# Prologue of the conditioned transformer block: QKV weight split by column pieces, and the first modulation coefficients formed on the Activation engine

A Trainium2 kernel in raw Bass, reviewed for correctness before it was run.

## The reference

~~~python
import numpy as np
import jax
import jax.numpy as jnp
def _softmax(x, axis=-1):
    return jax.nn.softmax(x, axis=axis)
def _gelu(x):
    return jax.nn.gelu(x, approximate=True)
def _silu(x):
    return jax.nn.silu(x)
def _sigmoid(x):
    return jax.nn.sigmoid(x)
def _layernorm(x, axis=-1, eps=1e-05):
    m = jnp.mean(x, axis=axis, keepdims=True)
    v = jnp.var(x, axis=axis, keepdims=True)
    return (x - m) / jnp.sqrt(v + eps)
def _scatter_add(tgt, idx, src, axis=0):
    return tgt.at[idx].add(src)
def _segment_sum(src, seg, n):
    return jax.ops.segment_sum(src, seg, n)
kernel_name = 'mk_cond_seq_d1_seqx_r2_4bd396'
def setup_inputs(seed: int=0):
    np.random.seed(seed)
    _w = jnp.asarray
    def _rec_inputs():
        import jax
        import jax.numpy as jnp
        _rk = jax.random.key(seed)
        x = -0.0002928 + 1 * jax.random.normal(jax.random.fold_in(_rk, 1), (8, 1024, 512), jnp.float32)
        _lenS = 1024 - jax.random.randint(jax.random.fold_in(_rk, 7), (8,), 0, max(1, 1024 // 4) + 1, jnp.int32)
        _lenS2 = 1024 - jax.random.randint(jax.random.fold_in(_rk, 8), (8,), 0, max(1, 1024 // 4) + 1, jnp.int32)
        cond_1024 = 0.0061147 + 1.02565 * jax.random.normal(jax.random.fold_in(_rk, 11), (8, 512), jnp.float32)
        return (x, cond_1024)
    x, cond_1024 = _rec_inputs()
    def _L0_cond_setup():
        import jax, jax.numpy as jnp
        import numpy as np
        D = 512
        H = 16
        HD = 4 * D
        B, T = (4, 512)
        EPS = 1e-05
        def _layernorm(x, g, b):
            mu = jnp.mean(x, axis=-1, keepdims=True)
            var = jnp.mean(jnp.square(x - mu), axis=-1, keepdims=True)
            return (x - mu) * jax.lax.rsqrt(var + EPS) * g + b
        def _attention(x, Wqkv, Wproj, bproj):
            b, t, c = x.shape
            hd = c // H
            qkv = (x @ Wqkv).reshape(b, t, 3, H, hd).transpose(2, 0, 3, 1, 4)
            q, k, v = (qkv[0], qkv[1], qkv[2])
            scale = hd ** (-0.5)
            scores = jnp.einsum('bhqd,bhkd->bhqk', q, k) * scale
            causal = jnp.tril(jnp.ones((t, t), bool))
            scores = jnp.where(causal, scores, -jnp.inf)
            attn = jax.nn.softmax(scores, axis=-1)
            out = jnp.einsum('bhqk,bhkd->bhqd', attn, v)
            out = out.transpose(0, 2, 1, 3).reshape(b, t, c)
            return out @ Wproj + bproj
        key = jax.random.key(seed)
        ks = jax.random.split(key, 12)
        s = 0.02
        return {'x': jax.random.normal(ks[0], (B, T, D), jnp.float32), 'condition': jax.random.normal(ks[1], (B, D), jnp.float32), 'Wqkv': jax.random.normal(ks[2], (D, 3 * D), jnp.float32) * s, 'Wproj': jax.random.normal(ks[3], (D, D), jnp.float32) * s, 'bproj': jnp.zeros((D,), jnp.float32), 'W1': jax.random.normal(ks[4], (D, HD), jnp.float32) * s, 'b1': jnp.zeros((HD,), jnp.float32), 'W2': jax.random.normal(ks[5], (HD, D), jnp.float32) * s, 'b2': jnp.zeros((D,), jnp.float32), 'g1': jnp.ones((D,), jnp.float32), 'be1': jnp.zeros((D,), jnp.float32), 'g2': jnp.ones((D,), jnp.float32), 'be2': jnp.zeros((D,), jnp.float32), 'Wada': jax.random.normal(ks[6], (D, 6 * D), jnp.float32) * s, 'bada': jax.random.normal(ks[7], (6 * D,), jnp.float32) * s}
    _L0_cond_all = _L0_cond_setup()
    _L0_cond_in = {k: v for k, v in _L0_cond_all.items() if k in ('Wqkv', 'Wproj', 'bproj', 'W1', 'b1', 'W2', 'b2', 'g1', 'be1', 'g2', 'be2', 'Wada', 'bada')}
    del _L0_cond_all
    return {'x': x, 'cond_1024': cond_1024, 'L0_cond_Wqkv': _L0_cond_in['Wqkv'], 'L0_cond_Wproj': _L0_cond_in['Wproj'], 'L0_cond_bproj': _L0_cond_in['bproj'], 'L0_cond_W1': _L0_cond_in['W1'], 'L0_cond_b1': _L0_cond_in['b1'], 'L0_cond_W2': _L0_cond_in['W2'], 'L0_cond_b2': _L0_cond_in['b2'], 'L0_cond_g1': _L0_cond_in['g1'], 'L0_cond_be1': _L0_cond_in['be1'], 'L0_cond_g2': _L0_cond_in['g2'], 'L0_cond_be2': _L0_cond_in['be2'], 'L0_cond_Wada': _L0_cond_in['Wada'], 'L0_cond_bada': _L0_cond_in['bada']}
def reference(x, cond_1024, L0_cond_Wqkv, L0_cond_Wproj, L0_cond_bproj, L0_cond_W1, L0_cond_b1, L0_cond_W2, L0_cond_b2, L0_cond_g1, L0_cond_be1, L0_cond_g2, L0_cond_be2, L0_cond_Wada, L0_cond_bada):
    import jax
    import jax.numpy as jnp
    def _L0_cond_ref(x, condition, Wqkv, Wproj, bproj, W1, b1, W2, b2, g1, be1, g2, be2, Wada, bada):
        import jax, jax.numpy as jnp
        import numpy as np
        D = 512
        H = 16
        HD = 4 * D
        B, T = (4, 512)
        EPS = 1e-05
        def _layernorm(x, g, b):
            mu = jnp.mean(x, axis=-1, keepdims=True)
            var = jnp.mean(jnp.square(x - mu), axis=-1, keepdims=True)
            return (x - mu) * jax.lax.rsqrt(var + EPS) * g + b
        def _attention(x, Wqkv, Wproj, bproj):
            b, t, c = x.shape
            hd = c // H
            qkv = (x @ Wqkv).reshape(b, t, 3, H, hd).transpose(2, 0, 3, 1, 4)
            q, k, v = (qkv[0], qkv[1], qkv[2])
            scale = hd ** (-0.5)
            scores = jnp.einsum('bhqd,bhkd->bhqk', q, k) * scale
            causal = jnp.tril(jnp.ones((t, t), bool))
            scores = jnp.where(causal, scores, -jnp.inf)
            attn = jax.nn.softmax(scores, axis=-1)
            out = jnp.einsum('bhqk,bhkd->bhqd', attn, v)
            out = out.transpose(0, 2, 1, 3).reshape(b, t, c)
            return out @ Wproj + bproj
        mod = jax.nn.silu(condition) @ Wada + bada
        sh_a, sc_a, gt_a, sh_m, sc_m, gt_m = jnp.split(mod, 6, axis=1)
        xn = _layernorm(x, g1, be1)
        xm = xn * (1.0 + sc_a[:, None, :]) + sh_a[:, None, :]
        x = x + gt_a[:, None, :] * _attention(xm, Wqkv, Wproj, bproj)
        xn = _layernorm(x, g2, be2)
        xm = xn * (1.0 + sc_m[:, None, :]) + sh_m[:, None, :]
        h = jax.nn.gelu(xm @ W1 + b1, approximate=False)
        x = x + gt_m[:, None, :] * (h @ W2 + b2)
        return x
    x = _L0_cond_ref(x, cond_1024, L0_cond_Wqkv, L0_cond_Wproj, L0_cond_bproj, L0_cond_W1, L0_cond_b1, L0_cond_W2, L0_cond_b2, L0_cond_g1, L0_cond_be1, L0_cond_g2, L0_cond_be2, L0_cond_Wada, L0_cond_bada)
    return x
_drawn_inputs = setup_inputs
def setup_inputs(seed=0):
    import zlib
    import numpy as np
    out = dict(_drawn_inputs(seed))
    spreads = {'L0_cond_bproj': (0.0, 0.281),
     'L0_cond_b1': (0.0, 0.533),
     'L0_cond_b2': (0.0, 0.32),
     'L0_cond_g1': (1.0, 0.6),
     'L0_cond_be1': (0.0, 0.8),
     'L0_cond_g2': (1.0, 0.6),
     'L0_cond_be2': (0.0, 0.8)}
    factors = {'L0_cond_Wqkv': 3.113, 'L0_cond_Wproj': 3.082, 'L0_cond_bada': 8.0}
    for name, (base, spread) in spreads.items():
        noise = np.random.default_rng([zlib.crc32(name.encode()), seed]).standard_normal(out[name].shape)
        drawn = base * np.exp(spread * noise) if base else spread * noise
        out[name] = jnp.asarray(drawn.astype(out[name].dtype))
    for name, factor in factors.items():
        out[name] = (out[name] * factor).astype(out[name].dtype)
    return out
~~~

## The kernel before

This version passed the check below.

Parts that the change does not touch are left out, as marked.

~~~python
from contextlib import ExitStack
import concourse.bass as bass
from concourse import mybir
ALU = mybir.AluOpType
ACT = mybir.ActivationFunctionType
AX_X = mybir.AxisListType.X
F32 = mybir.dt.float32
F32R = mybir.dt.float32r
BF16 = mybir.dt.bfloat16
P = 128
EPS = 1e-5
MASKED = -1e30
LOWEST = -3e38
GH = 4
HALF = 512
QUART = 256
NCH = 20
SLOTS = NCH // 2
BODY_STEPS = 2 * NCH
BODY_SLOTS = 2 * SLOTS
ERING = 8
SRING = 2
XB = 512
NXR = XB // P
AHEAD = 3
A_TURNS = 4
A_NQK, A_NV = 8, 4
A_ITEMS = A_NQK + A_NV
A_MM = 12
A_SHARES = ((6, 0, 6), (2, 8, 2), (6, 0, 6), (1, 5, 1, 5), (2, 8, 2), (5, 1, 5, 1)) * 2
A_STORE_LAG = 2
LATE_END, HIGH_LATE, LOW_LATE, STORE_LATE = 5, 2, 3, 4
Q, K = 0, 1
HIGH = (1, 0)
LOW = (0, 1)
QK_RING = 4
V_RING = 4
TURN_AT, TURN_AFTER = (23, 29, 33, 35), (7, 9, 10, 11)
TURN_AFTER_ALONE = (7, 8, 9, 10)
SPLIT_AT, SPLIT_LAST_AT = {37: 0, 38: 1, 39: 2}, 0
LOAD_X_AT = (2, 3, 4, 5)
LN_STATS_AT, LN_AGGR_AT, LN_NORM_AT = (8, 10, 12, 14), 15, (17, 18, 19, 20)
MAX_AT = {1: (1, 3), 3: (1, 4), 5: (1, 5), 7: (1, 6), 9: (1, 7), 11: (1, 8)} | {15: (2, 0), 17: (2, 1), 19: (2, 2)}
MAX_ALONE_AT = {(1, 5): (0, 0), (1, 6): (0, 1), (1, 7): (0, 2), (1, 8): (0, 3), (1, 9): (0, 4), (2, 0): (0, 5),
                (2, 1): (0, 6), (2, 3): (0, 7), (2, 4): (0, 8), (2, 7): (1, 0), (2, 8): (1, 1), (2, 9): (1, 2)}
TURN_ALONE_AT, PLACE_ALONE_AT = (2, 6), (2, 8)
MOD_FORM_AT, MOD_TURN_AT = 7, 9
JOIN_AT, MAX_TURN_AT = 12, 14
PLACE_AT = {15: (1, 1), 1: (0, 0)}
LOAD_MAX_AT, LOAD_V_AT = 9, 12
O_COPY_AT = {10: (0, 0), 16: (0, 1), 0: (1, 2), 2: (1, 3)}
O_STORE_AT = {11: (0, 0), 17: (0, 1), 1: (1, 2), 3: (1, 3)}
LOAD_QK_AT = {8: 3, 14: 2, 18: 1}
LOAD_K0_AT, LOAD_Q0_AT = 2, 0
RA = 256
OUT_LAG = 3
ATT_AT, ATT_SPLIT_AT, BASE_AT = 0, 1, 4
INVERT_AT, INVERT_FIRST_AT = {5: (0,), 7: (1,), 14: (2,), 15: (3,)}, {6: (0,), 7: (1,), 14: (2,), 15: (3,)}
PROJECT_AT = (4, 5)
RESIDUAL_AT = (5, 6)
STATS_AT, RSTD_AT, NORM_AT, TURN2_AT, MODULATE2_AT, REST_AT = 7, 8, 9, {9: (0,), 10: (1,), 11: (2,), 12: (3,)}, 12, 15
ROWS_HI_AT, ROWS_LO_AT = 13, 14
TURN2_SECOND_AT, SOONER = {9: (0, 1), 10: (2,), 11: (3,)}, 1
FINISH_AT = OUT_LAG - 1
FIRST_LOAD_AT, FIRST_GATES_AT, FIRST_RELOAD_AT = 12, 20, 30
FIRST_PROJECT_AT, FIRST_RSTD_AT, FIRST_MODULATE_AT = (25, 26), 28, 37
FIRST_HIDDEN = 2
LAST_OUT = ((13, 0), (14, 0), (13, 1), (15, 0), (14, 1), (15, 1))
W2_SHIFT, W2_EARLY, W2_EARLY_AT = 4, 2, 36
PIECE_BODY = 13
PIECE_AT = {7: 0, 15: 1, 23: 2, 31: 3}
PIECE_LOW_LAG = 2
SMALL = sum(-(-n // 8) * 8 for n in (128, 64, 64, 32, 24, 8, 4, 4, 32, 64, 32, 128))
# ... lines 74 to 80 left out
MAXES = (
    (((4, 0, 0, 512),), None),
    (((5, 0, 0, 512),), None),
    (((6, 0, 0, 512),), None),
    (((0, 0, 0, 128), (2, 0, 0, 384)), slice(0, 4, 3)),
    (((1, 0, 0, 256), (5, 1, 512, 256)), slice(1, 4, 2)),
    (((7, 1, 512, 512),), slice(3, 4)),
    (((3, 0, 0, 512),), slice(3, 4)),
    (((4, 1, 512, 128), (6, 1, 512, 384)), slice(0, 4, 3)),
    (((7, 0, 0, 512),), None),
)
NMX = len(MAXES)
MASKED_PIECES = [n for n, (_, diag) in enumerate(MAXES) if diag is not None]
def placed(chunks):
    return [(*chunk, sum(c[3] for c in chunks[:n])) for n, chunk in enumerate(chunks)]
CHUNKS = score_chunks()
DIAG = [c for c, (_, kt, q0, _) in enumerate(CHUNKS) if q0 == P * kt]
DIAG_SLOTS = [i for i in range(SLOTS) if 2 * i in DIAG]
OTHER_SLOTS = [i for i in range(SLOTS) if i not in DIAG_SLOTS]
SUM_GROUPS = {True: [(0, 1, 2), (3,), (4, 5)] + [(i,) for i in range(6, SLOTS)], False: [(i,) for i in range(SLOTS)]}
HALF_ADDED = [i for g in SUM_GROUPS[True] for i in g[1:]]
HALF_ADDS = len(HALF_ADDED)
# ... lines 103 to 107 left out
SUMS_END = {with_a: [g[-1] for g in groups] for with_a, groups in SUM_GROUPS.items()}
assert all({groups[-2][-1], groups[-1][-1]} <= set(DIAG_SLOTS) and groups[-1] == (9,) for groups in SUM_GROUPS.values())
LAST_SLOT = {CHUNKS[2 * i][0]: i for i in DIAG_SLOTS}
# ... lines 111 to 128 left out
def build(nc, x, cond, Wqkv, Wproj, bproj, W1, b1, W2, b2, g1, be1, g2, be2, Wada, bada, out):
    B, T, D = x.shape
    H, HD = 16, 32
    F = W1.shape[1]
    KT = D // P
    FT = F // P
    ROWS = B * T
    QK3 = 3 * D
    SCALE = float(HD) ** -0.5
    IPB = H // GH
    NIT = B * IPB
    NU = NIT // 2
    NXB = ROWS // XB
    NA = ROWS // RA
    NR = RA // P
    KTN = T // P
# ... lines 145 to 147 left out
    qk_dram = nc.dram_tensor("qk_split", (2, IPB, P, 2, ROWS), F32, kind="Internal").ap()
    v_dram = nc.dram_tensor("values", (ROWS, D), F32, kind="Internal").ap()
    o_dram = nc.dram_tensor("attended", (D, ROWS), F32, kind="Internal").ap()
    s_dram = nc.dram_tensor("sums", (H, ROWS), F32, kind="Internal").ap()
    mod_dram = nc.dram_tensor("modulation", (6, B, D), F32, kind="Internal").ap()
    with ExitStack() as keep:
        sems = {}
        def sem(name):
            if name not in sems:
                sems[name] = keep.enter_context(nc.semaphore(name))
            return sems[name]
        def sb(stack, name, shape, dt=F32):
            return stack.enter_context(nc.sbuf_tensor(name, shape, dt))
        def sb_full_low(stack, name, shape):
            with nc.sbuf_tensor(name + "_full", shape, F32) as full:
                pass
            return full, sb(stack, name + "_l", shape, F32R)
        def psum(stack, name, shape):
            return stack.enter_context(nc.psum_tensor(name, shape, F32))
        ident = sb(keep, "ident", [P, P])
        coef = sb(keep, "coef", [P, 4, B, KT])
        b1c = sb(keep, "b1c", [P, FT])
        gb = sb(keep, "gb", [P, 4, KT])
        power = sb(keep, "power", [P, NXR])
        att = ExitStack()
# ... lines 173 to 179 left out
        with nc.sbuf_tensor("wada", [P, 6, KT, D], F32) as wada:
# ... lines 181 to 256 left out
        A_NLO = A_NQK
# ... lines 258 to 265 left out
        def w2_piece(t, n):
            return t[:, w2_at(2 * n):w2_at(2 * n) + 2, :]
        def mod_turned(n, k):
            at = mod_place(n, k // 2)[0]
            return psS[:, at // 32, k * B:(k + 1) * B]
# ... lines 271 to 295 left out
        def key_cols(kt, par):
            c = P * kt + (T if kt < 2 and par else 0)
            return slice(c, c + P)
        block = keep.enter_context(nc.Block())
        @block.sync
        def _(sp):
# ... lines 302 to 332 left out
            def o_store(u, it, n):
# ... lines 334 to 336 left out
                past(sp, "sp")
                cols = bass.ds(b * T + QUART * (3 - n), QUART)
                sp.dma_start(o_dram[bass.ds(hg * P, P), cols], o_sb[:, n % 2, 0:QUART]).then_inc(o_stored[n % 2], 16)
                sp.dma_start(s_dram[bass.ds(hg * GH, GH), cols], o_sb[0:P:HD, n % 2, QUART:2 * QUART])\
                  .then_inc(o_stored[n % 2], 16)
            def load_rows(u, ahead, p, kind, tile, cols, done):
                b, hg = group(u, ahead)
                src = qk_dram[kind, hg].rearrange("(j c) s r -> j c s r", j=GH) if isinstance(u, int) else \
                    qk_dram[kind, bass.ds(hg, 1)].rearrange("a (j c) s r -> (a j) c s r", j=GH)
                src = src[:, :, :, bass.ds(b * T + QUART * p, QUART)]
                sp.dma_start(tile[0:2 * HD, :, cols].bitcast(F32), src.rearrange("j c s r -> (c s) j r"))\
                  .then_inc(done[p], 16)
                sp.dma_start(tile[2 * HD:3 * HD, :, cols].bitcast(F32),
                             src[:, :, HIGH[kind]].rearrange("j c r -> c j r")).then_inc(done[p], 16)
            def load_k(u, ahead, p):
# ... lines 352 to 354 left out
                c = QUART * p if p or ahead % 2 == 0 else T
                load_rows(u, ahead, p, K, kst, slice(c, c + QUART), k_loaded)
            def load_q(u, ahead, p):
                wait(sp, sem("scores_ready"), u * (2 * BODY_STEPS) + (ahead - 1) * (2 * NCH) + 4 * (LAST_SLOT[p] + 1))
                past(sp, "sp")
                c = QUART * (p % 2)
                load_rows(u, ahead, p, Q, qst[:, p // 2], slice(c, c + QUART), q_loaded)
            def load_max(u, ahead):
                b, hg = group(u, ahead)
# ... lines 364 to 408 left out
            sp.wait_ge(sem("mod_stored"), 32)
            sp.wait_ge(sem("mod_turned"), 2)
            load_v(0, 0)
            for n in range(2, A_NQK):
# ... lines 413 to 544 left out
        def _(pe):
# ... lines 546 to 550 left out
            pe.wait_ge(sem("silu_ready"), 1)
            def modulation(first, end):
                for n in range(first, end):
                    pe.wait_ge(sem(f"wada_loaded{n}"), 16)
                jobs = [(n, half) for n in range(first, end) for half in range(2)] if first == 0 else \
                    [(n, None) for n in range(first, end)]
                for k in range(KT):
                    for n, half in jobs:
                        at, part, c = mod_place(n, half or 0)
                        cols = slice(0, D) if half is None else slice(256 * half, 256 * (half + 1))
                        w = cols.stop - cols.start
                        mm = pe.matmul(psT[at:at + B, part, c:c + w], sT[:, k, :], wada[:, n, k, cols],
                                       start=(k == 0), stop=(k == KT - 1), skip_group_check=True)
                mm.then_inc(sem("mod_formed"), 1)
            def mod_turn(shift, scale, ready):
                pe.wait_ge(sem("mod_ready"), ready)
                for n in (shift, scale):
                    for k in range(KT):
                        at, part, first = mod_place(n, k // 2)
                        mm = pe.transpose(mod_turned(n, k), mod[at:at + B, part, first + k % 2 * P:first + (k % 2 + 1) * P],
                                          ident[at:at + B, at:at + B])
                mm.then_inc(sem("mod_turned"), 1)
            modulation(0, 2)
            mod_turn(0, 1, 4)
            def a_turn(ia, k, alone):
# ... lines 576 to 588 left out
                mm.then_inc(sem("a_turned"), 1)
            def a_item(ia, n, first, end, alone, turns):
                bank = item_bank(n, alone)
                if first == 0:
                    if alone and ia == 0 and n < 2:
                        pe.wait_ge(sem("a_modulated"), A_TURNS - 1 + n)
# ... lines 595 to 602 left out
                    else:
                        pe.wait_ge(sem("a_copied"), ia * A_ITEMS + n)
                for q in range(first, end):
                    k = q // 3
                    if n == 0 and q % 3 == 0:
# ... lines 608 to 617 left out
                    if n == A_ITEMS - 1 and q % 3 == 2 and k < KT - 1:
                        mm.then_inc(sem("xm_freed"), 1)
                if end == A_MM and first < A_MM:
                    mm.then_inc(sem("a_formed"), 1)
            def max_item(u, ahead, n, masks):
# ... lines 623 to 627 left out
                for qt, part, k0, w, col in placed(MAXES[n][0]):
                    for h in range(GH):
                        rows = slice(HD * h, HD * (h + 1))
                        mm = pe.matmul(psS[:, h, col:col + w], qmx[rows, ahead % 2, qt * P:(qt + 1) * P],
                                       kmx[rows, ahead % 2, k0:k0 + w], start=True, stop=True,
# ... lines 633 to 644 left out
            def scores(u, s, hp, with_a):
# ... lines 646 to 651 left out
                if hp == 0 and kt % 2 == 0 and quarter == 3:
                    pe.wait_ge(k_loaded[kt // 2], (u * 2 + h + 1) * 32)
                first = 2 * s + hp
                wait(pe, sem("exp_done"), u * (2 * BODY_STEPS) + (first - 1 if with_a or first < 3 else first - 2))
                bank = score_bank(s, hp, with_a)
                for d in range(2):
# ... lines 658 to 694 left out
            def diagonal_sums(u, t):
# ... lines 696 to 700 left out
                if i in DIAG_SLOTS:
                    place, slots, _ = sum_place(h, i, with_a)
                    first = 0 if len(slots) > 1 else P
                    if first:
                        for hd in range(GH):
                            pe.matmul(psO[HD * hd:HD * (hd + 1), QUART:QUART + P], ones[:],
# ... lines 707 to 709 left out
                    for hd in range(GH):
                        mm = pe.matmul(psO[HD * hd:HD * (hd + 1), QUART + first:2 * QUART], ones[:],
                                       es[:, place, hd, 0:QUART - first], start=False, stop=True, skip_group_check=True)
                        if hd == 0 and len(slots) > 1:
                            mm.then_inc(sem("summed"), len(slots) - 1)
# ... lines 715 to 752 left out
                        max_turn(u, h + 1)
                    if piece and not between:
                        max_item(u, h + piece[0], piece[1], not with_a)
                    if turn and piece:
                        a_turn(u + AHEAD + 1, TURN_AT.index(s), False)
                    if slot:
                        t = s // 2
                        if sums and (piece or not between):
                            added_sums(u, t - 2, with_a)
                        values(u, t - 1)
                        if with_ln and s == TURN_AT[-1]:
                            a_turn(u + AHEAD + 1, A_TURNS - 1, False)
                        diagonal_sums(u, t - 1)
                    if late:
                        a_item(u + AHEAD, *at, False, with_ln)
                    if last and s in FIRST_PROJECT_AT:
                        project(0, 0, FIRST_PROJECT_AT.index(s))
            for k in range(A_TURNS):
                a_turn(0, k, True)
            for ia in range(AHEAD):
                for n in range(A_ITEMS):
                    if ia == 0 and n < 2:
                        pe.wait_ge(sem("wqkv_lo"), n + 1)
                    if ia == 0 and n == A_NQK:
                        pe.wait_ge(sem("wqkv_lo_pool"), KT)
                    a_item(ia, n, 0, A_MM, True, False)
                    if (ia, n) == (0, MOD_FORM_AT):
                        modulation(2, 6)
                    if (ia, n) == (0, MOD_TURN_AT):
                        mod_turn(3, 4, 8)
                    if (ia, n) in MAX_ALONE_AT:
                        ahead, piece = MAX_ALONE_AT[ia, n]
                        if (ahead, piece) == (0, 0):
                            pe.wait_ge(sem("coef_ready"), 2 * KT)
                        max_item(0, ahead, piece, False)
                    if (ia, n) == TURN_ALONE_AT:
                        max_turn(0, 0)
                    if n in TURN_AFTER_ALONE:
                        a_turn(ia + 1, TURN_AFTER_ALONE.index(n), True)
            pe.wait_ge(sem("kst_set"), 1)
            pe.wait_ge(sem("ones_set"), 1)
            body(0, True, True)
            for u in range(1, NU - AHEAD - 1):
# ... lines 796 to 858 left out
        def _(act):
            def load_bada(n, half):
                at, part, c = mod_place(n, half or 0)
                cols = slice(n * D, (n + 1) * D) if half is None else slice(n * D + 256 * half, n * D + 256 * (half + 1))
                act.dma_start(bada_sb[at:at + B, part, c:c + cols.stop - cols.start], bada[cols].partition_broadcast(B))\
                   .then_inc(sem(f"bada_loaded{part}"), 16)
            for n in range(2):
                for half in range(2):
                    load_bada(n, half)
            for n, v in enumerate((g1, be1, g2, be2)):
                act.dma_start(gb[:, n], v).then_inc(sem("small_loaded"), 16)
            act.wait_ge(sem("cond_turned"), 1)
            act.activation(silu[:, 0], psA[:, 0, 0:KT * B], ACT.Exp, scale=-1.0).then_inc(sem("cond_exp"), 1)
            act.dma_start(b1c[:], b1).then_inc(sem("small_loaded"), 16)
            for n in range(2, 6):
                load_bada(n, None)
            def a_modulate(ia, k, alone):
                b = ia // 2
                act.wait_ge(sem("a_turned"), ia * A_TURNS + k + 1)
                ca, cb = (coef[:, w, b, k:k + 1] if isinstance(ia, int) else
                          coef[:, w, bass.ds(b, 1), k] for w in (0, 1))
                act.activation(modulated(ia, k), psA[:, turn_bank(ia, k, alone), :].rearrange("p (r c) -> p r c", c=P),
                               ACT.Identity, scale=ca, bias=cb).then_inc(sem("a_modulated"), 1)
            def a_copy(ia, n, alone):
                if n < A_NQK:
# ... lines 884 to 891 left out
            def exps(u, s, with_a):
# ... lines 893 to 897 left out
                for hp in range(2):
                    act.wait_ge(sem("scores_ready"), (u * BODY_STEPS + s) * 2 + hp + 1)
                    act.activation(e[:, s % ERING, 2 * hp:2 * hp + 2, 0:w], score_bank(s, hp, with_a)[:, :, 0:w],
                                   ACT.Exp, scale=SCALE).then_inc(sem("exp_done"), 1)
            def o_copy(u, it, n):
                i = u * 2 + it
# ... lines 904 to 923 left out
            def modulate2(u, par):
                b = u // IPB
                act.wait_ge(sem("turned2"), 4 * u + 4)
                for k in range(KT):
                    ca, cb = (coef[:, w, b, k:k + 1] if isinstance(u, int) else
                              coef[:, w, bass.ds(b, 1), k] for w in (2, 3))
                    a = act.activation(a_full[par][:, k, :], a_full[par][:, k, :], ACT.Identity, scale=ca, bias=cb)
                a.then_inc(sem("y2_done"), 1)
            def w2_high(n):
# ... lines 933 to 939 left out
            def body(u, with_a, with_ln, after_a, pieces):
                last = isinstance(u, int) and u == NU - 1
                for s in range(BODY_STEPS):
                    h, r = divmod(s, NCH)
                    if r in O_COPY_AT:
                        back, n = O_COPY_AT[r]
                        if not (isinstance(u, int) and u == 0 and h < back):
                            o_copy(u, h - back, n)
                    exps(u, s, with_a)
                    item = ended(u, s - 1, with_a, after_a)
                    if item and item[1] >= A_NQK:
                        v_store(*item)
                    if r in PLACE_AT and not (last and h + PLACE_AT[r][0] == 2):
                        place_max(u, h + PLACE_AT[r][0], PLACE_AT[r][1])
                    if with_a and item_ended(s) is not None:
                        a_copy(u + AHEAD, item_ended(s), False)
                    if with_ln and s in TURN_AT:
                        a_modulate(u + AHEAD + 1, TURN_AT.index(s), False)
                    if s in PIECE_AT and PIECE_AT[s] < pieces:
                        piece_high(u, PIECE_AT[s])
                    if last and s == FIRST_MODULATE_AT:
                        act.wait_ge(sem("small_loaded"), 5 * 16)
                        modulate2(0, 0)
            def wqkv_high(c):
                act.wait_ge(sem(f"wqkv_loaded{c}"), 16)
                cols = slice(c * D, (c + 1) * D)
                act.activation(wqkv_h[:, :, cols], wqkv[:, :, cols], ACT.Copy).then_inc(sem("wqkv_hi"), 1)
            def a_high_alone(ia, n):
                act.wait_ge(sem("a_copied"), ia * A_ITEMS + n + 1)
                act.activation(qk_hl[:, n % QK_RING, HIGH[n % 2]].bitcast(F32R), qk_hl[:, n % QK_RING, LOW[n % 2]],
                               ACT.Copy).then_inc(sem("qk_hi"), 1)
            wqkv_high(0)
            act.wait_ge(sem("coef_ready"), KT)
            for k in range(A_TURNS):
                a_modulate(0, k, True)
            for c in (1, 2):
                wqkv_high(c)
            for ia in range(AHEAD):
                for n in range(A_ITEMS):
                    a_copy(ia, n, True)
                    if n < A_NQK:
                        a_high_alone(ia, n)
                    if n > A_NQK:
                        v_store(ia, n - 1)
                    if n in TURN_AFTER_ALONE:
                        a_modulate(ia + 1, TURN_AFTER_ALONE.index(n), True)
                    if (ia, n) == PLACE_ALONE_AT:
                        place_max(0, 0, 1)
                v_store(ia, A_ITEMS - 1)
            act.wait_ge(sem("masks_ready"), 1)
            act.activation(mask_b[:], mask_q[:, 0], ACT.Copy).then_inc(sem("products_ready"), 1)
            act.wait_ge(sem("ident_ready"), 1)
            act.activation(ident_b[:], ident[:], ACT.Copy).then_inc(sem("products_ready"), 1)
            body(0, True, True, False, 0)
            for u in range(1, NU - AHEAD - 1):
                body(u, True, True, True, 0)
            body(NU - AHEAD - 1, True, False, True, 0)
            body(NU - AHEAD, False, False, True, 4)
# ... lines 998 to 1003 left out
            def gelu(u, m):
                wait(act, sem("mlp_done"), u * FT + m - 3)
                act.wait_ge(sem("hidden_ready"), u * FT + m + 1)
                act.activation(h_full[:, m % 4, :], psH[:, m % 4, 0:RA], ACT.Gelu, bias=b1c[:, m:m + 1])\
                   .then_inc(sem("gelu_done"), 1)
            def rows(u, par, prepare):
                for m in range(FT):
                    if isinstance(u, int) and u == 0 and m % 2 == 1 and m + 1 < FT:
                        w2_high((m + 1) // 2)
                    gelu(u, m)
                    if prepare and m == MODULATE2_AT - (SOONER if isinstance(u, int) and u == 0 else 0):
                        modulate2(u + 1, 1 - par)
            for par in range(2):
                rows(par, par, True)
            with act.Fori(1, NA // 2 - 1) as uu:
                for par in range(2):
                    rows(uu * 2 + par, par, True)
            rows(NA - 2, 0, True)
            rows(NA - 1, 1, False)
        @block.vector
        def _(dve):
            dve.memset(mx[:], LOWEST).then_inc(sem("mx_set"), 1)
            dve.wait_ge(sem("cond_exp"), 1)
            dve.tensor_scalar_add(silu[:, 0], silu[:, 0], 1.0).then_inc(sem("silu_step"), 1)
            dve.wait_ge(sem("silu_step"), 1)
            dve.reciprocal(silu[:, 1], silu[:, 0]).then_inc(sem("silu_step"), 1)
            dve.wait_ge(sem("silu_step"), 2)
            dve.tensor_tensor(sT[:].rearrange("p k b -> p (k b)"), psA[:, 0, 0:KT * B], silu[:, 1], ALU.mult)\
               .then_inc(sem("silu_ready"), 1)
            def wqkv_low(c):
                dve.wait_ge(sem("wqkv_hi"), c + 1)
                cols = slice(c * D, (c + 1) * D)
                dve.tensor_tensor(wqkv_l[:, :, cols], wqkv[:, :, cols], wqkv_h[:, :, cols].bitcast(F32),
                                  ALU.subtract).then_inc(sem("wqkv_lo"), 1)
            def modulation(part, w):
                dve.wait_ge(sem(f"bada_loaded{part}"), 4 * 16)
                dve.wait_ge(sem("mod_formed"), part + 1)
                for at in range(0, P, 32):
                    dve.tensor_tensor(mod[at:at + B, part, 0:w], psT[at:at + B, part, 0:w], bada_sb[at:at + B, part, 0:w],
                                      ALU.add).then_inc(sem("mod_ready"), 1)
            def coefficients(c, shift, scale):
                dve.wait_ge(sem("mod_turned"), c + 1)
                for k in range(KT):
                    for w in range(2):
                        dve.tensor_scalar(coef[:, 2 * c + w, :, k], mod_turned(scale, k), 1.0,
                                          gb[:, 2 * c + w, k:k + 1], ALU.add, ALU.mult).then_inc(sem("coef_step"), 1)
                dve.wait_ge(sem("coef_step"), 2 * KT * (c + 1))
                for k in range(KT):
                    dve.tensor_tensor(coef[:, 2 * c + 1, :, k], coef[:, 2 * c + 1, :, k], mod_turned(shift, k), ALU.add)\
                       .then_inc(sem("coef_ready"), 1)
            def ln_stats(ia, r):
                dve.wait_ge(sem(f"x_loaded{r}"), 16 * (ia + 1))
                dve.bn_stats(stats[:, r], xin[:, r]).then_inc(sem("ln_stats"), 1)
            def ln_aggregate(ia):
                for r in range(NXR):
                    dve.wait_ge(sem("ln_stats"), ia * NXR + r + 1)
                    past(dve, "dve")
                    dve.bn_aggr(aggr[:, r], stats[:, r]).then_inc(sem("ln_aggr"), 1)
                dve.wait_ge(sem("ln_aggr"), ia * NXR + NXR)
                dve.tensor_scalar_add(veps[:], aggr[:, :, 1], EPS).then_inc(sem("ln_veps"), 1)
            def normalise(ia, r):
                dve.wait_ge(sem("ln_rstd"), ia + 1)
                if isinstance(ia, int) and 0 < ia <= AHEAD:
                    dve.wait_ge(sem("xm_lo"), ia * KT)
# ... lines 1068 to 1079 left out
            def a_split(ia, k):
                dve.wait_ge(sem("a_modulated"), ia * A_TURNS + k + 1)
                if not (isinstance(ia, int) and ia == 0):
# ... lines 1083 to 1085 left out
                    else:
                        dve.wait_ge(sem("a_formed"), ia * A_ITEMS)
                high, low = (t[:, k].rearrange("p (r c) -> p r c", c=P) for t in (xm_h, xm_l))
                dve.tensor_copy(high, modulated(ia, k)).then_inc(sem("xm_hi"), 1)
                dve.wait_ge(sem("xm_hi"), ia * KT + k + 1)
                dve.tensor_tensor(low, modulated(ia, k), high.bitcast(F32), ALU.subtract).then_inc(sem("xm_lo"), 1)
            def a_high(ia, n):
                if n < A_NQK:
# ... lines 1094 to 1111 left out
            def max_join(u, ahead):
                i = u * 2 + ahead
                dve.wait_ge(sem("max_reduced"), i * NMX + NMX)
                first, second = (mx[:, part].rearrange("p h (s t) -> p s h t", s=2) for part in range(2))
                dve.tensor_tensor(mxc[:], first, second, ALU.max).then_inc(sem("max_joined"), 1)
            def max_row(u, ahead):
                i = u * 2 + ahead
# ... lines 1119 to 1129 left out
                        max_row(u, h + 1)
                    if with_a and s == SPLIT_LAST_AT and not (isinstance(u, int) and u == 0):
                        a_split(u + AHEAD, KT - 1)
                    if with_ln and s in SPLIT_AT:
                        a_split(u + AHEAD + 1, SPLIT_AT[s])
                    if r in MAX_AT:
                        d, n = MAX_AT[r]
                        if not (last and h + d >= 2):
                            max_item(u, h + d, n, with_a)
                    item = formed(u, s, 1, HIGH_LATE, with_a, after_a)
                    if item:
                        a_high(*item)
                    if with_ln and s in LN_STATS_AT:
                        ln_stats(u + AHEAD + 1, LN_STATS_AT.index(s))
                    if with_ln and s == LN_AGGR_AT:
                        ln_aggregate(u + AHEAD + 1)
                    if with_ln and s in LN_NORM_AT:
                        normalise(u + AHEAD + 1, LN_NORM_AT.index(s))
            layer_norm(0)
            dve.wait_ge(sem("small_loaded"), 5 * 16)
            coefficients(0, 0, 1)
            wqkv_low(0)
            for k in range(KT):
                a_split(0, k)
            wqkv_low(1)
            dve.wait_ge(sem("mx_set"), 1)
            dve.wait_ge(sem("masks_ready"), 1)
            for ia in range(AHEAD):
                for n in range(A_ITEMS):
                    if (ia, n) in MAX_ALONE_AT:
                        max_item(0, *MAX_ALONE_AT[ia, n], True)
                    if (ia, n) == TURN_ALONE_AT:
                        max_join(0, 0)
                        max_row(0, 0)
                    if n == 3 and ia < AHEAD - 1:
                        layer_norm(ia + 1)
                    if (ia, n) == (0, MOD_FORM_AT + 1):
                        modulation(1, D)
                    if (ia, n) == (1, 0):
                        coefficients(1, 3, 4)
                    if (ia, n) == (AHEAD - 1, 2):
                        for r in range(NXR):
                            ln_stats(AHEAD, r)
                        ln_aggregate(AHEAD)
                    if (ia, n) == (AHEAD - 1, 4):
                        for r in range(NXR):
# ... lines 1176 to 1234 left out
            def turn2(u, par, b):
                dve.wait_ge(sem("xn2_ready"), u + 1)
                for a in range(4):
                    rows = xc[32 * a:32 * (a + 1)].rearrange("p r (k b c) -> p k r b c", k=KT, b=4)
                    cols = a_full[par][32 * b:32 * (b + 1)].rearrange("p k (r a c) -> p k r a c", r=NR, a=4)
                    t = dve.transpose(cols[:, :, :, a], rows[:, :, :, b])
                t.then_inc(sem("turned2"), 1)
            def rest(u, par):
# ... lines 1243 to 1330 left out
        def _(pool):
# ... lines 1332 to 1343 left out
            pool.wait_ge(sem("kst_set"), 1)
            def low(dst, full, high):
                return pool.tensor_tensor(dst, full, high.bitcast(F32), ALU.subtract)
            def a_rstd(ia):
                pool.wait_ge(sem("ln_veps"), ia + 1)
# ... lines 1349 to 1373 left out
            def add(u, t, with_a):
                h, i = divmod(t, SLOTS)
                place, slots, last = sum_place(h, i, with_a)
                first, second, to = e[:, 2 * t % ERING], e[:, (2 * t + 1) % ERING], es[:, place]
                if i in DIAG_SLOTS:
                    pool.wait_ge(sem("masked"), (u * 2 + h) * len(DIAG) + 2 * DIAG_SLOTS.index(i) + 2)
                    first, second, to = first[:, :, P:QUART], second[:, :, 0:P], to[:, :, 0:P]
                else:
                    pool.wait_ge(sem("exp_done"), (u * BODY_STEPS + 2 * t + 2) * 2)
# ... lines 1383 to 1392 left out
                past(pool, "pool")
                pool.tensor_tensor(to, first, second, ALU.add).then_inc(sem("added"), 1)
            def piece_low(u, q, part):
                n = (u - PIECE_BODY) * 4 + q
                cols = slice(part * 512, (part + 1) * 512)
                pool.wait_ge(sem("w1p_hi"), n + 1)
                low(wa_l[:, bass.ds(n, 1), cols], wa[:, bass.ds(n, 1), cols], wa_h[:, bass.ds(n, 1), cols])\
                    .then_inc(sem("w1p_lo"), 1)
            def rstd_2(u):
                pool.wait_ge(sem("ln2_veps"), u + 1)
                pool.tensor_tensor(rstd2[:], veps2[:], power[:, 0:NR], ALU.pow).then_inc(sem("ln2_rstd"), 1)
            def body(u, with_a, with_ln, after_a, pieces):
                for s in range(BODY_STEPS):
                    mask(u, s)
                    if s % 2 == 0:
                        half_add(u, s // 2, with_a)
                    else:
                        add(u, s // 2, with_a)
                    item = formed(u, s, 1, LOW_LATE, with_a, after_a)
                    if item:
                        a_low(*item)
                    if with_ln and s == LN_AGGR_AT:
                        a_rstd(u + AHEAD + 1)
                    if isinstance(u, int) and u == NU - 1 and s == FIRST_RSTD_AT:
                        rstd_2(0)
                    for part in range(2):
                        q = PIECE_AT.get(s - PIECE_LOW_LAG - 2 * part)
                        if q is not None and q < pieces:
                            piece_low(u, q, part)
            a_rstd(0)
            pool.wait_ge(sem("wqkv_hi"), 3)
            for k in range(KT):
                low(wqkv_l[:, k, 2 * D:3 * D], wqkv[:, k, 2 * D:3 * D], wqkv_h[:, k, 2 * D:3 * D])\
                    .then_inc(sem("wqkv_lo_pool"), 1)
            for ia in range(AHEAD):
                for n in range(A_ITEMS):
                    if n == 3:
                        a_rstd(ia + 1)
                    a_low(ia, n)
            pool.wait_ge(sem("xm_lo"), (AHEAD + 1) * KT)
            past(pool, "pool")
            body(0, True, True, False, 0)
            with pool.Fori(1, NU - AHEAD - 1) as u:
                body(u, True, True, True, 0)
            body(NU - AHEAD - 1, True, False, True, 0)
            body(NU - AHEAD, False, False, True, 4)
            body(NU - 2, False, False, False, 4)
            body(NU - 1, False, False, False, 2)
            def w2_low(n):
                pool.wait_ge(sem("w2_hi"), n + 1)
                low(w2_piece(w2_l, n), w2_piece(w2_full, n), w2_piece(w2_h, n)).then_inc(sem("w2_lo"), 1)
            def hidden_low(u, m):
# ... lines 1445 to 1458 left out
_INS = ['x', 'cond_1024', 'L0_cond_Wqkv', 'L0_cond_Wproj', 'L0_cond_bproj', 'L0_cond_W1', 'L0_cond_b1',
        'L0_cond_W2', 'L0_cond_b2', 'L0_cond_g1', 'L0_cond_be1', 'L0_cond_g2', 'L0_cond_be2', 'L0_cond_Wada',
        'L0_cond_bada']
_BY_PARTITION = ['L0_cond_b1', 'L0_cond_g1', 'L0_cond_be1', 'L0_cond_g2', 'L0_cond_be2']
_OUTS = [((8, 1024, 512), 'float32')]
def kernel(**inputs):
# ... lines 1465 to 1470 left out
    for name in _INS:
# ... lines 1472 to 1475 left out
        args.append(nc.dram_tensor(f"in_{name}_dram", a.shape, _mybir.dt.from_np(a.dtype), kind="ExternalInput").ap())
    for i, (shape, dtype) in enumerate(_OUTS):
        dt = _mybir.dt.from_np(_np.dtype(dtype))
        args.append(nc.dram_tensor(f"out_{i}_dram", shape, dt, kind="ExternalOutput").ap())
# ... lines 1480 to 1484 left out
~~~

## The change

The change shortens the path to the first projection items. The high/low split of the Q and K weights is cut so that the first head group's 128 columns of each come first and the other columns follow once the first activations have been modulated. The first layer norm's `(1 + scale) * g` and `(1 + scale) * be` move from the Vector engine to the Activation engine as one fused `scale=g, bias=g` activation. That leaves the Vector engine only the shift add. Semaphore counts on the Tensor, Vector and Pool engines are renumbered to match the new pieces.

~~~diff
--- before.py
+++ after.py
@@ -770,9 +770,9 @@
             for k in range(A_TURNS):
                 a_turn(0, k, True)
             for ia in range(AHEAD):
                 for n in range(A_ITEMS):
-                    if ia == 0 and n < 2:
+                    if ia == 0 and n < 4:
                         pe.wait_ge(sem("wqkv_lo"), n + 1)
                     if ia == 0 and n == A_NQK:
                         pe.wait_ge(sem("wqkv_lo_pool"), KT)
                     a_item(ia, n, 0, A_MM, True, False)
@@ -959,22 +959,33 @@
                         piece_high(u, PIECE_AT[s])
                     if last and s == FIRST_MODULATE_AT:
                         act.wait_ge(sem("small_loaded"), 5 * 16)
                         modulate2(0, 0)
-            def wqkv_high(c):
+            def wqkv_high(c, first=0, end=D):
                 act.wait_ge(sem(f"wqkv_loaded{c}"), 16)
-                cols = slice(c * D, (c + 1) * D)
+                cols = slice(c * D + first, c * D + end)
                 act.activation(wqkv_h[:, :, cols], wqkv[:, :, cols], ACT.Copy).then_inc(sem("wqkv_hi"), 1)
+            def coefficients(c, scale):
+                act.wait_ge(sem("small_loaded"), 4 * 16)
+                act.wait_ge(sem("mod_turned"), c + 1)
+                for k in range(KT):
+                    for w in range(2):
+                        g = gb[:, 2 * c + w, k:k + 1]
+                        act.activation(coef[:, 2 * c + w, :, k], mod_turned(scale, k), ACT.Identity, scale=g, bias=g)\
+                           .then_inc(sem("coef_step"), 1)
             def a_high_alone(ia, n):
                 act.wait_ge(sem("a_copied"), ia * A_ITEMS + n + 1)
                 act.activation(qk_hl[:, n % QK_RING, HIGH[n % 2]].bitcast(F32R), qk_hl[:, n % QK_RING, LOW[n % 2]],
                                ACT.Copy).then_inc(sem("qk_hi"), 1)
-            wqkv_high(0)
+            wqkv_high(0, 0, P)
+            coefficients(0, 1)
+            wqkv_high(1, 0, P)
             act.wait_ge(sem("coef_ready"), KT)
             for k in range(A_TURNS):
                 a_modulate(0, k, True)
-            for c in (1, 2):
-                wqkv_high(c)
+            wqkv_high(0, P, D)
+            wqkv_high(1, P, D)
+            wqkv_high(2)
             for ia in range(AHEAD):
                 for n in range(A_ITEMS):
                     a_copy(ia, n, True)
                     if n < A_NQK:
@@ -1029,11 +1040,11 @@
             dve.reciprocal(silu[:, 1], silu[:, 0]).then_inc(sem("silu_step"), 1)
             dve.wait_ge(sem("silu_step"), 2)
             dve.tensor_tensor(sT[:].rearrange("p k b -> p (k b)"), psA[:, 0, 0:KT * B], silu[:, 1], ALU.mult)\
                .then_inc(sem("silu_ready"), 1)
-            def wqkv_low(c):
-                dve.wait_ge(sem("wqkv_hi"), c + 1)
-                cols = slice(c * D, (c + 1) * D)
+            def wqkv_low(high, c, first, end):
+                dve.wait_ge(sem("wqkv_hi"), high)
+                cols = slice(c * D + first, c * D + end)
                 dve.tensor_tensor(wqkv_l[:, :, cols], wqkv[:, :, cols], wqkv_h[:, :, cols].bitcast(F32),
                                   ALU.subtract).then_inc(sem("wqkv_lo"), 1)
             def modulation(part, w):
                 dve.wait_ge(sem(f"bada_loaded{part}"), 4 * 16)
@@ -1042,9 +1053,9 @@
                     dve.tensor_tensor(mod[at:at + B, part, 0:w], psT[at:at + B, part, 0:w], bada_sb[at:at + B, part, 0:w],
                                       ALU.add).then_inc(sem("mod_ready"), 1)
             def coefficients(c, shift, scale):
                 dve.wait_ge(sem("mod_turned"), c + 1)
-                for k in range(KT):
+                for k in range(KT) if c else ():
                     for w in range(2):
                         dve.tensor_scalar(coef[:, 2 * c + w, :, k], mod_turned(scale, k), 1.0,
                                           gb[:, 2 * c + w, k:k + 1], ALU.add, ALU.mult).then_inc(sem("coef_step"), 1)
                 dve.wait_ge(sem("coef_step"), 2 * KT * (c + 1))
@@ -1147,12 +1158,14 @@
                         normalise(u + AHEAD + 1, LN_NORM_AT.index(s))
             layer_norm(0)
             dve.wait_ge(sem("small_loaded"), 5 * 16)
             coefficients(0, 0, 1)
-            wqkv_low(0)
+            wqkv_low(1, 0, 0, P)
             for k in range(KT):
                 a_split(0, k)
-            wqkv_low(1)
+            wqkv_low(2, 1, 0, P)
+            wqkv_low(3, 0, P, D)
+            wqkv_low(4, 1, P, D)
             dve.wait_ge(sem("mx_set"), 1)
             dve.wait_ge(sem("masks_ready"), 1)
             for ia in range(AHEAD):
                 for n in range(A_ITEMS):
@@ -1419,9 +1432,9 @@
                         q = PIECE_AT.get(s - PIECE_LOW_LAG - 2 * part)
                         if q is not None and q < pieces:
                             piece_low(u, q, part)
             a_rstd(0)
-            pool.wait_ge(sem("wqkv_hi"), 3)
+            pool.wait_ge(sem("wqkv_hi"), 5)
             for k in range(KT):
                 low(wqkv_l[:, k, 2 * D:3 * D], wqkv[:, k, 2 * D:3 * D], wqkv_h[:, k, 2 * D:3 * D])\
                     .then_inc(sem("wqkv_lo_pool"), 1)
             for ia in range(AHEAD):
~~~

## The check

The check is the build for the chip, then a run in the instruction-level simulator with its race detector on. The run must end, and the outputs must be finite and agree with the reference within bounds. The ways it can end:

A. it passes
B. a data race: two accesses to the same memory (SBUF, PSUM or DRAM) that nothing orders, a PSUM bank conflict among them
C. a semaphore race: a wait that different increments can meet, or an increment or clear that is not ordered with a wait and can change what the wait sees
D. deadlock or hang: instructions wait on each other for ever, whether the build finds the cycle, the simulator stops, or the run times out
E. NaN or inf turns up in an output or on the way
F. wrong values: finite, but they differ from the reference by more than the check allows
G. a read of memory that was never written or still holds another tile's data, or an access out of bounds
H. the build refuses the kernel: no space, an operand or instruction that the hardware rules do not allow, or a check of the builder such as low-precision accumulation
I. the chip stops the program with an error

## The review, before the run

**Weight split, counts.** ACT increments `wqkv_hi` in this order: Q[0:P] = 1, K[0:P] = 2, Q[P:D] = 3, K[P:D] = 4, V = 5. DVE calls `wqkv_low(1,0,0,P)`, `(2,1,0,P)`, `(3,0,P,D)`, `(4,1,P,D)`, so each wait matches its piece. Pool's V part waits for 5. `wqkv_lo` ends at 4.

PE waits `n + 1` for n < 4. The old waits show that even items are Q and odd items are K. With groups taken in order, item 2 needs Q[P:2P] (count 3) and item 3 needs K[P:2P] (count 4). Later items follow in program order. Each semaphore has one incrementing engine. Safe.

**In-place lows.** If `wqkv` and `wqkv_l` come from `sb_full_low`, they share bytes. DVE overwrites only columns whose high part is counted, and ACT's later reads use disjoint columns. Interleaved column ranges already ran concurrently before the change.

**Deadlock.** ACT now needs `mod_turned >= 1` and `wqkv_loaded1` before `a_modulate`. PE's `mod_turn(0, 1, 4)` depends on DVE's `mod_ready`, and none of it depends on the new ACT work. DVE's waits for 3 and 4 come after `a_split(0, k)`, and ACT reaches those highs right after its four `a_modulate` calls. No cycle is visible.

**Coefficients, numerics and layout.** `Identity(scale*g + g)` equals `(scale + 1) * g` apart from rounding. The `[P, B]` input and strided `[P, B]` output agree, and `g` is a `[P, 1]` pointer. `for k in range(KT) if c else ()` parses as intended.

**`coef_step`.** ACT makes increments 1–8. DVE waits for 8 before it can make 9–16, then waits for 16. The two writers are ordered. ACT's own write of `coef[:, 0]` is ordered with its later scale read through `coef_step`, DVE and `coef_ready >= KT`.

**PSUM.** ACT reads `mod_turned(scale, k)` after PE's last transpose. DVE reads the shift part only after all eight ACT reads. PE's next `mod_turn` needs `mod_ready` 8, which DVE makes later. No shared-bank overlap found.

**`small_loaded`, the place that deserves least trust.** ACT issues four DMAs on it: `for n, v in enumerate((g1, be1, g2, be2))`. It then waits for `cond_turned`, runs the Exp, and issues a fifth DMA on the same semaphore: `act.dma_start(b1c[:], b1).then_inc(sem("small_loaded"), 16)`. Nothing waits for the first four before the fifth goes out.

Later the new ACT function says `act.wait_ge(sem("small_loaded"), 4 * 16)`. By then five DMAs may be in flight, worth 80 in total. The value 64 can be reached by g1 + be1 + g2 + be2. It can also be reached by be1 + g2 + be2 + b1c while g1 has not landed, or by partial counts from all five.

`cond_turned` orders nothing here, since the shown chain through cond and the Exp never waits on `gb`. `mod_turned` does not help either. The ACT wait for the full 80 comes only at `FIRST_MODULATE_AT`, and DVE's wait for 80 comes too late to order ACT's read of `gb`.

The Trainium skill, "DMA: Bandwidth & Descriptors", says completion is not FIFO per issuing engine. It also says that two in-flight DMAs sharing a semaphore can fill each other's count. Being on the same ACT queue is therefore no defence.

The old code never waited for part of this semaphore: both old waits shown are `5 * 16`, even where DVE's next call needed only g1 and be1. Elsewhere the shown loads use separate semaphores or full counts (`wada_loaded{n}`, `wqkv_loaded{c}`, `bada_loaded{part}` at `4 * 16`).

The wait can be met by different sets of increments. The result is an unordered `gb` read, which the detector would most naturally report at the semaphore. In simulated time the `gb` loads probably land early, so wrong values are unlikely to show first. Waiting for `5 * 16`, or giving b1c its own semaphore, would close it.

Chances: A 17%, B 11%, C 64%, D 3%, E 1%, F 1%, G 1%, H 2%, I 0%.

Forecast: C

## The result

The version failed with a semaphore race.

~~~text
SemaphoreRace: Activation (I-18519) waits for semaphore $208 small_loaded >= 64, which can be met by Activation (I-18505) (incremented it to 16), Activation (I-18506) (incremented it to 32), Activation (I-18507) (incremented it to 48), Activation (I-18508) (incremented it to 64) and also by Activation (I-18506) (incremented it to 32), Activation (I-18507) (incremented it to 48), Activation (I-18508) (incremented it to 64), Activation (I-18511) (incremented it to 80): on hardware the wait may pass after either.
~~~

## The repair

A later version passed the same check. Against the failing version:

~~~diff
--- before.py
+++ after.py
@@ -959,19 +959,19 @@
                         piece_high(u, PIECE_AT[s])
                     if last and s == FIRST_MODULATE_AT:
                         act.wait_ge(sem("small_loaded"), 5 * 16)
                         modulate2(0, 0)
             def wqkv_high(c, first=0, end=D):
                 act.wait_ge(sem(f"wqkv_loaded{c}"), 16)
                 cols = slice(c * D + first, c * D + end)
                 act.activation(wqkv_h[:, :, cols], wqkv[:, :, cols], ACT.Copy).then_inc(sem("wqkv_hi"), 1)
             def coefficients(c, scale):
-                act.wait_ge(sem("small_loaded"), 4 * 16)
+                act.wait_ge(sem("small_loaded"), 5 * 16)
                 act.wait_ge(sem("mod_turned"), c + 1)
                 for k in range(KT):
                     for w in range(2):
                         g = gb[:, 2 * c + w, k:k + 1]
                         act.activation(coef[:, 2 * c + w, :, k], mod_turned(scale, k), ACT.Identity, scale=g, bias=g)\
                            .then_inc(sem("coef_step"), 1)
             def a_high_alone(ia, n):
                 act.wait_ge(sem("a_copied"), ia * A_ITEMS + n + 1)
                 act.activation(qk_hl[:, n % QK_RING, HIGH[n % 2]].bitcast(F32R), qk_hl[:, n % QK_RING, LOW[n % 2]],
~~~

## Why

**The fault.** Five DMAs issued by the Activation engine share the semaphore `small_loaded`. Four come from `for n, v in enumerate((g1, be1, g2, be2)):`, each ending in `.then_inc(sem("small_loaded"), 16)`. After a wait on `cond_turned` and one Exp activation, the same engine issues the fifth: `act.dma_start(b1c[:], b1).then_inc(sem("small_loaded"), 16)`. None of these lines waits for the first four to land, so all five may be in flight together.

The change adds an Activation function `coefficients` that begins with `act.wait_ge(sem("small_loaded"), 4 * 16)`. It is called as `coefficients(0, 1)`, later in the engine's order than all five loads. At that point the semaphore can reach 80, while the wait asks for 64.

**The arithmetic.** Five increments of 16 are available and the wait needs four of them. The tool names two sets. The first is I-18505 to I-18508, reaching 64. The second leaves out I-18505 and adds I-18511.

The numbers fit the code. Four consecutive DMAs are the four `gb` loads. Then come a wait and an activation, and I-18511 is the `b1c` load. The second set is therefore `be1`, `g2`, `be2` and `b1c`, without `g1`. The first value the new code reads is `gb[:, 0, k:k + 1]`, which is `g1`. A wait for 64, which either set can meet, does not show that `g1` has landed.

Nothing else closes the gap. `mod_turned` is raised by the Tensor engine at the end of a chain through the condition and the `wada` weights, and no shown line of that chain waits for `gb`. Issue order on one engine does not give completion order for DMAs.

The earlier version had no such wait. Its shown waits on `small_loaded`, on the Vector engine before `coefficients(0, 0, 1)` and on the Activation engine before `modulate2(0, 0)`, both ask for `5 * 16`. The Vector engine's next call needed only `g1` and `be1` of these loads, but the full total was what made that wait unambiguous. Moving the product to another engine brought a new wait sized to the loads it seemed to need.

**The repair.** One line changes: `4 * 16` becomes `5 * 16`. Since the five loads can contribute 80 in all, only the complete set meets the wait, and `g1` and `be1` must then have landed. This cures the fault; it does not merely quiet the report. It cannot deadlock on the fifth load, which the same engine issued earlier. The price is that the first coefficients now also wait for `b1c`, which they do not read.

The rest of the change stays as it was in the version that passed. The weight pieces, the `wqkv_hi` and `wqkv_lo` counts, the Pool wait for 5, the split of `coef_step` between two engines and the `scale=g, bias=g` form have nothing to do with this failure.

**Not settled.** The message shows that the wait is ambiguous. It does not show that `gb` was unready when read in that run, and no comparison of the failing version's values is shown. Issuing the `b1c` load after the wait should also work. So should a separate semaphore for `b1c`, if the two other `5 * 16` waits are lowered to match, since they could otherwise never be met, and the reads of `b1c` wait on the new one; neither was run.

## On a chip

It could do harm: the Trainium skill's page "DMA: Bandwidth & Descriptors" says that completion is not FIFO per issuing engine, and that DMAs in flight on one semaphore can fill each other's count, with stale data observed on trn2 in one test program. Here the `g1` or `be1` columns could be read before they land and give wrong coefficients without an error. How likely that is with these small early loads ahead of a longer modulation chain is not measured.

## The review in hindsight

The review was right in the letter, the line and the alternative set of increments. The deciding step was counting what was issued on `small_loaded` before the new wait, not only what the wait seemed to need: "It can also be reached by be1 + g2 + be2 + b1c while g1 has not landed". The tool printed that same set.

It also closed the two likely excuses. It checked that `cond_turned` and `mod_turned` order nothing for `gb`, and it rejected being on the same queue as a defence. Comparing with the old `5 * 16` waits showed why the earlier version was clean.

Of its two proposed repairs, the wait for `5 * 16` is the one that passed. The separate semaphore for `b1c` was not run, and it would also need the two other `5 * 16` waits changed, which the review does not mention. No real flaw shows in the argument.

## What to carry to other kernels

When a wait is added to a DMA semaphore that already exists, list every DMA on it that may have been issued before the wait passes, and compare their total with the waited value. A smaller value can be met without the one load that matters, even when all loads come from one engine in order. Wait for the full total, or give the data a semaphore of its own and recount every wait on the old one. Look for this when work moves to another engine and gets a new wait sized to the loads it reads.
